# A change to a kernel

A Trainium2 kernel in Tile. Each change is traced through the code before it is run; then its result is given, and at the end why.

## The inputs

From the reference program:

~~~python
kernel_name = 'mk_gps_d2_gnn_r16_a85ec9'
~~~

The reference program's inputs, by name, type and shape:

~~~text
x: float32 [3125, 256]
src: int32 [100000]
dst: int32 [100000]
L0_gnn_W: float32 [256, 256]
L0_gnn_b: float32 [256]
L0_gnn_bn_w: float32 [256]
L0_gnn_bn_b: float32 [256]
L0_mix_Wq: float32 [4, 256, 256]
L0_mix_Wk: float32 [4, 256, 256]
L0_mix_Wv: float32 [4, 256, 256]
L0_mix_Wo: float32 [4, 256, 256]
L0_mix_bo: float32 [4, 256]
L0_mix_ln1_g: float32 [4, 256]
L0_mix_ln1_b: float32 [4, 256]
L0_mix_W1: float32 [4, 256, 1024]
L0_mix_b1: float32 [4, 1024]
L0_mix_W2: float32 [4, 1024, 256]
L0_mix_b2: float32 [4, 256]
L0_mix_ln2_g: float32 [4, 256]
L0_mix_ln2_b: float32 [4, 256]
L0_ffn_W_gat: float32 [256, 16]
L0_ffn_att_src: float32 [4, 4]
L0_ffn_att_dst: float32 [4, 4]
L0_ffn_b_gat: float32 [16]
L0_ffn_ln_gamma: float32 [16]
L0_ffn_ln_beta: float32 [16]
L0_ffn_W1: float32 [4, 256, 512]
L0_ffn_b1: float32 [4, 512]
L0_ffn_W2: float32 [4, 512, 256]
L0_ffn_b2: float32 [4, 256]
L0_ffn_edge_index: int32 [2, 65536]
L1_gnn_W1a: float32 [256, 512]
L1_gnn_b1a: float32 [512]
L1_gnn_W1b: float32 [512, 512]
L1_gnn_b1b: float32 [512]
L1_gnn_W2a: float32 [512, 512]
L1_gnn_b2a: float32 [512]
L1_gnn_W2b: float32 [512, 256]
L1_gnn_b2b: float32 [256]
L1_gnn_eps1: float32 []
L1_gnn_eps2: float32 []
L1_mix_Wqkv: float32 [1536, 256]
L1_mix_Wout: float32 [256, 512]
L1_mix_bout: float32 [256]
L1_ffn_gamma: float32 [256]
L1_ffn_beta: float32 [256]
L1_ffn_Wr: float32 [256, 8]
L1_ffn_br: float32 [8]
L1_ffn_W1: float32 [8, 256, 512]
L1_ffn_b1: float32 [8, 512]
L1_ffn_W2: float32 [8, 512, 256]
L1_ffn_b2: float32 [8, 256]
~~~

## The kernel

This version passes the check below. Parts that the changes do not touch are left out, as marked.

~~~python
from contextlib import ExitStack
import concourse.bass as bass
import concourse.tile as tile
from concourse import mybir
from concourse.masks import make_identity
from concourse._compat import with_exitstack
F32 = mybir.dt.float32
BF16 = mybir.dt.bfloat16
I32 = mybir.dt.int32
AF = mybir.ActivationFunctionType
OP = mybir.AluOpType
AX = mybir.AxisListType
PSUM = bass.MemoryType.PSUM
DRAM = bass.MemoryType.DRAM
P = 128
N = 3125
D = 256
NT = 25
NG = 7
# ... lines 20 to 24 left out
NST = (2 * N + EX * (SLOT - 1)) // SLOT
# ... lines 26 to 36 left out
WIDE = 8
TAIL = 2 * WIDE
ALONE = 12 * WIDE
HELD = 8
PACE = 1.05
COLS = 32
CLR = 3056
# ... lines 44 to 65 left out
def tile_gps(ctx: ExitStack, tc: tile.TileContext, a, out):
    nc = tc.nc
    V, S, G, T = nc.vector, nc.scalar, nc.gpsimd, nc.tensor
    const = ctx.enter_context(tc.tile_pool(name="const", bufs=1))
    small = ctx.enter_context(tc.tile_pool(name="small", bufs=2))
    work = ctx.enter_context(tc.tile_pool(name="work", bufs=2))
    dram = ctx.enter_context(tc.tile_pool(name="dram", bufs=1, space=DRAM))
    def ctile(shape, name, dt=F32):
        return const.tile(shape, dt, name=name, tag=name)
    ident = ctile([P, P], "ident")
    make_identity(nc, ident)
# ... lines 77 to 97 left out
    xs = ctile([P, NT, D], "xs")
    xn_d = dram.tile([N, D], F32, name="xn_d")
    xf_d = dram.tile([P, 2, N], F32, name="xf_d")
    AT = dram.tile([P * CLR * 25], F32, name="AT")
    A1 = dram.tile([P * CLR * 25], BF16, name="A1")
    C2 = dram.tile([P * CLR * 25], F32, name="C2")
# ... lines 104 to 108 left out
    AT2 = AT[0:NN].rearrange("(r c) -> r c", c=N)
    A12 = A1[0:NN].rearrange("(r c) -> r c", c=N)
    C22 = C2[0:NN].rearrange("(r c) -> r c", c=N)
    def rsqrt(var, r, shape):
        k = 1
        for s in shape:
            k *= s
        def t_(nm, dt=F32):
            return small.tile([P, k], dt, name=nm, tag=f"{nm}_{k}")
        v, h, y, z = t_("rs_v"), t_("rs_h", I32), t_("rs_y"), t_("rs_z")
        vv = v[:r]
        if len(shape) == 2:
            vv = vv.rearrange("p (a b) -> p a b", a=shape[0])
        V.tensor_scalar(vv, var, EPS, None, op0=OP.add)
        V.tensor_scalar(h[:r], v[:r].bitcast(I32), 1, None, op0=OP.logical_shift_right)
        V.tensor_scalar(y[:r].bitcast(I32), h[:r], -1.0, 1597463007.0, op0=OP.mult, op1=OP.add)
        for _ in range(3):
            V.scalar_tensor_tensor(z[:r], y[:r], -0.5, y[:r], op0=OP.mult, op1=OP.mult)
            V.tensor_tensor(z[:r], z[:r], v[:r], op=OP.mult)
            V.scalar_tensor_tensor(y[:r], z[:r], 1.5, y[:r], op0=OP.add, op1=OP.mult)
        return y
    def ln_stats(xaps, r):
        k = len(xaps)
        mv = small.tile([P, 4, 2], F32, name="ln_mv", tag="ln_mv")
        for j, x in enumerate(xaps):
            st = small.tile([P, 6], F32, name="ln_st", tag="ln_st", bufs=4)
            V.bn_stats(st[:r], x)
            V.bn_aggr(mv[:r, j, :], st[:r])
        rstd = rsqrt(mv[:r, :k, 1], r, [k])
# ... lines 138 to 147 stand in the diff
    def transposed(ps, outT, naps, r, g=None, b=None, tag="tr", bufs=2):
        n = (len(naps) - 1) * P + r
        for c in range(2):
            p = ps.tile([P, 512], F32, name="tr", tag=tag, bufs=bufs)
            for j, x in enumerate(naps):
                T.transpose(p[:, j * P:j * P + r], x[:, c * P:(c + 1) * P], ident[:r, :r])
            if g is not None:
                S.activation(outT[:, c, :n], p[:, :n], AF.Identity, scale=g[c], bias=b[c])
            elif c:
                S.activation(outT[:, c, :n], p[:, :n], AF.Copy)
            else:
                V.tensor_copy(outT[:, c, :n], p[:, :n])
    def load_rows(dst, src, g, eng=None):
        eng = eng or nc.sync
        ts = tiles_of(g)
        if len(ts) == 4:
            eng.dma_start(dst, src[512 * g:512 * (g + 1), :].rearrange("(t p) d -> p t d", p=P))
        else:
            eng.dma_start(dst[:LAST, 0, :], src[512 * g:N, :])
    def store_rows(dst, src, g):
        ts = tiles_of(g)
        if len(ts) == 4:
            nc.sync.dma_start(dst[512 * g:512 * (g + 1), :].rearrange("(t p) d -> p t d", p=P), src)
        else:
            nc.sync.dma_start(dst[512 * g:N, :], src[:LAST, 0, :])
    def add_bias(p, r, row):
        T.matmul(p, lhsT=ones_row[0:1, :r], rhs=row, start=False, stop=True)
    def experts_hidden(ps, pool, w1, xT, n, nhb, bias, bufs=10):
        hid = []
        for hb in range(nhb):
# ... lines 178 to 182 left out
            S.activation(h[:, :n], ph[:, :n], AF.Gelu, bias=bias[hb])
            hid.append(h)
        return hid
    def chunks_of(used):
        out = [([1], False), ([WIDE - 1], False)] + [([WIDE], False)] * (HELD - 2)
        out += [([WIDE, WIDE], False)] * ((ALONE - WIDE * (HELD - 1)) // (2 * WIDE))
# ... lines 189 to 195 left out
    def keys(ep, ps, src, dst, n_edges, by_src, tag):
        rows, rest = n_edges // P, n_edges % P
        used = rows + (rest > 0)
        width = sum(sum(ws) for ws, _ in chunks_of(used)) if by_src else used
        nb = -(-width // P)
        key = ep.tile([P, nb * P], F32, name=f"key{tag}", tag=f"key{tag}")
        flat = dram.tile([nb * P * P], F32, name=f"keys_{tag}")
        with tc.tile_pool(name=f"eload{tag}", bufs=1) as lp:
            si = lp.tile([P, nb, P], I32, name=f"si{tag}", tag=f"si{tag}")
            di = lp.tile([P, nb, P], I32, name=f"di{tag}", tag=f"di{tag}")
            full, part = rows // P, rows % P
# ... lines 207 to 209 left out
            for t, s in ((si, src), (di, dst)):
                nc.sync.dma_start(t[:, :full, :], s[0:full * P * P].rearrange("(b r q) -> r b q", r=P, q=P))
                if part:
                    nc.sync.dma_start(t[:part, full, :], s[full * P * P:rows * P].rearrange("(r q) -> r q", q=P))
                if rest:
                    nc.sync.dma_start(t[part:part + 1, full, :rest],
                                      s[rows * P:n_edges].rearrange("(o f) -> o f", o=1))
            sf = lp.tile([P, nb, P], F32, name=f"sf{tag}", tag=f"sf{tag}")
            df = lp.tile([P, nb, P], F32, name=f"df{tag}", tag=f"df{tag}")
            kf = lp.tile([P, nb, P], F32, name=f"kf{tag}", tag=f"kf{tag}")
            V.tensor_scalar(sf, si, float(N - 1), None, op0=OP.min)
            V.tensor_copy(df, di)
            if by_src:
                V.scalar_tensor_tensor(kf, sf, float(N), df, op0=OP.mult, op1=OP.add)
            else:
                V.scalar_tensor_tensor(kf, df, float(N), sf, op0=OP.mult, op1=OP.add)
            V.tensor_scalar(df, df, float(N) - 0.5, BAD, op0=OP.is_gt, op1=OP.mult)
            V.tensor_tensor(kf, kf, df, op=OP.add)
            nc.sync.dma_start(flat.rearrange("(b r q) -> r b q", r=P, q=P), kf)
            for b in range(nb):
                p = ps.tile([P, P], F32, name="kt", tag="kt", bufs=2)
                T.transpose(p, kf[:, b, :], ident)
                V.tensor_copy(key[:, b * P:(b + 1) * P], p)
        return key, width, used, flat
    def split_rows(r):
        return [(0, r)] if r % 16 == 0 else [(0, r - r % 16), (r - r % 16, r)]
    class Edges:
        after = mybir.DependencyInfo(mybir.DependencyClass.Sync, mybir.DependencyReason.DATA)
        order = mybir.DependencyInfo(mybir.DependencyClass.NoSync, mybir.DependencyReason.DATA)
        def __init__(self, ep, w_before, dump, key, width, used, rows, mat, tag):
            self.ep, self.w_before, self.dump = ep, w_before, dump
            self.key, self.used, self.rows = key, used, rows
            self.flat = mat.rearrange("(n o) -> n o", o=1)
            self.val = ep.tile([P, width], F32, name=f"val{tag}", tag=f"val{tag}")
# ... lines 244 to 249 stand in the diff
            w = c1 - c0
            if w <= 0:
                return
            val, idx = self.val[:, c0:c1], self.idx[:, c0:c1]
            for c in range(c0, c1, win):
                k = min(win, c1 - c)
                if win == TAIL:
                    yield from self.prepare_tail(c, k)
                    self.made = c + k
                    if c + k < c1:
                        yield
# ... lines 261 to 269 stand in the diff
                    junk = ep.tile([P, WIDE * P], BF16, name="junk", tag="junk", bufs=2)
                    u = (WIDE - 1 - j) * P
                    V.scalar_tensor_tensor(junk[:, :k * P], self.kr[:, at:at + k * P], key[:, c + j:c + j + 1],
                                           self.w_before[:, u:u + k * P], op0=OP.is_equal, op1=OP.mult,
                                           accum_out=self.val[:, c + j:c + j + 1])
                self.made = c + k
                if c + k < c1 and (k > PAIR or (c + k - c0) % WIDE == 0):
                    yield
            kc = key[:, c0:c0 + w]
            dump = self.dump
            sel = small.tile([P, COLS], F32, name="e_sel", tag="e_sel")
            rel = small.tile([P, COLS], F32, name="e_rel", tag="e_rel")
            V.tensor_scalar(sel[:, :w], kc, float(NN), None, op0=OP.is_lt)
            V.scalar_tensor_tensor(sel[:, :w], val, BEFORE, sel[:, :w], op0=OP.is_lt, op1=OP.mult)
            V.tensor_tensor(rel[:, :w], kc, dump[:, :w], op=OP.subtract)
            V.tensor_tensor(rel[:, :w], rel[:, :w], sel[:, :w], op=OP.mult)
            V.tensor_tensor(idx, rel[:, :w], dump[:, :w], op=OP.add)
            yield
        def prepare_tail(self, c, k):
            ep, key = self.ep, self.key
            halves = [(h, min(WIDE, k - h)) for h in range(0, k, WIDE)]
            kr = []
            for h, w in halves:
                kr.append(ep.tile([P, WIDE * P], F32, name="kr", tag="kr", bufs=3))
                nc.sync.dma_start(kr[-1][:, :w * P], self.rows[(c + h) * P:(c + h + w) * P]
                                  .rearrange("(o f) -> o f", o=1).to_broadcast([P, w * P]))
            more = small.tile([P, TAIL], F32, name="e_more", tag="e_more")
            for j in range(k):
                for i, (h, w) in enumerate(halves):
                    junk = ep.tile([P, WIDE * P], BF16, name="junk", tag="junk", bufs=2)
                    if h <= j < h + WIDE:
                        u = (WIDE - 1 - (j - h)) * P
                        by = self.w_before[:, u:u + w * P]
                    else:
                        u = 0 if h < j else (2 * WIDE - 2) * P
                        by = self.w_before[:, None, u:u + P].to_broadcast([P, w, P])
                    out, kk = junk[:, :w * P], kr[i][:, :w * P]
                    if not h <= j < h + WIDE:
                        out, kk = (x.rearrange("p (b q) -> p b q", q=P) for x in (out, kk))
                    V.scalar_tensor_tensor(out, kk, key[:, c + j:c + j + 1], by, op0=OP.is_equal, op1=OP.mult,
# ... lines 310 to 314 left out
        def scatter(self, c, end, other=None):
            if c < self.used:
# ... lines 317 to 320 left out
                first, last = c == 0, c == self.used - 1
                if not first and not last:
                    for o in self.started:
                        tc.declare_no_dep(s.ins, o.ins, reason="no index twice in a window")
                if not first:
# ... lines 326 to 333 left out
    def both(ea, eb, clear_b):
        chunks = chunks_of(ea.used)
        for i, (ws, paired) in enumerate(chunks):
            if i == 0:
                for hs, _ in chunks[:HELD]:
                    yield from ea.prepare(sum(hs), hs[0])
                c = 0
            elif i >= HELD:
                c = ea.made
                yield from ea.prepare(sum(ws), ws[0])
            col = eb.made
            if paired:
                yield from eb.prepare(PAIR * len(ws), PAIR)
                for _ in clear_b:
                    pass
            for w in ws:
                ea.queued = []
                for j in range(w):
                    ea.scatter(c + j, j == w - 1, eb)
                c += w
                eb.queued = []
                if paired:
                    for j in range(PAIR):
                        eb.scatter(col + j, j == PAIR - 1 or col + j == 0, ea)
                    col += PAIR
        while eb.made < eb.width:
            c0 = eb.made
            yield from eb.prepare(COLS, TAIL)
            for c in range(c0, eb.made):
                eb.scatter(c, (c - c0) % TAIL == TAIL - 1 or c == eb.made - 1)
    edge_stack = ExitStack()
    ep = edge_stack.enter_context(tc.tile_pool(name="ep", bufs=1, side="right"))
    with ExitStack() as st:
        zero = ep.tile([P, CLR // 4], F32, name="zero", tag="zero")
        V.memset(zero, 0.0)
        def clear(mat):
            m = mat.rearrange("(p b f) -> p b f", p=P, f=CLR // 4)
            for b in range(25):
                nc.sync.dma_start(m[:, 4 * b:4 * b + 4, :], zero[:, None, :].to_broadcast([P, 4, CLR // 4]))
                yield
        def clear_own():
            yield from clear(C2)
            own = C2[0:N * (N + 1)].rearrange("(a b c) -> a b c", b=NT, c=N + 1)[:, :, 0:1]
            nc.sync.dma_start(own, each[:N // NT, :, :])
            yield
        each = ep.tile([P, NT, 1], F32, name="each", tag="each")
        V.memset(each, 1.0)
        first, later = clear(AT), clear_own()
        def steps(it, n):
            for _ in range(n):
                next(it, None)
        steps(first, 4)
        with tc.tile_pool(name="ps_keys", bufs=1, space=PSUM) as ps:
            key_a = keys(ep, ps, a["src"], a["dst"], E0, True, "a")
            steps(first, 3)
# ... lines 389 to 395 stand in the diff
        V.memset(strip[:, 0, :], BEFORE)
        V.memset(strip[:, 1:3, :], 1.0)
        G.affine_select(out=strip[:, 1, :], in_=strip[:, 1, :], compare_op=OP.is_ge, fill=BEFORE, base=0,
                        pattern=[[-1, P]], channel_multiplier=1)
        w_before = ps.tile([P, 2048], BF16, name="w_before", tag="w_before", bufs=1)
        for b in range(2 * WIDE - 1):
            T.transpose(w_before[:, b * P:(b + 1) * P], strip[:, (b >= WIDE - 1) + (b >= WIDE), :], ident_b)
        dumpf = ep.tile([P, COLS], F32, name="dump", tag="dump")
        G.iota(dumpf, pattern=[[P, COLS]], base=NN, channel_multiplier=1, allow_small_or_imprecise_dtypes=True)
        def layer_weights(l):
            wqkv = mw.tile([P, 2, 768], F32, name="wqkv", tag="wqkv")
            nc.sync.dma_start(wqkv, a["mix_wqkv"][l])
            wo = mw.tile([P, 2, D], F32, name="wo", tag="wo")
            nc.sync.dma_start(wo, a["mix_wo"][l])
            w1 = mw.tile([P, 2, 1024], F32, name="w1", tag="w1")
            nc.sync.dma_start(w1, a["mix_w1"][l])
            w2 = mw.tile([P, 8, D], F32, name="w2", tag="w2")
            nc.sync.dma_start(w2, a["mix_w2"][l])
            rows = mw.tile([1, 2 * D], F32, name="rows", tag="rows")
            nc.sync.dma_start(rows, a["mix_rows"][l:l + 1, :])
            return wqkv, wo, w1, w2, rows
# ... lines 417 to 435 stand in the diff
            steps(later, 1)
            share += PACE * n
            while share >= 1.0:
                share -= 1.0
                next(behind, None)
        scale = 32.0 ** -0.25
        for l in range(LAYERS):
            wqkv, wo, w1, w2, rows = weights[l] if l in weights else layer_weights(l)
            kmax = mp.tile([P, D], F32, name="kmax", tag="kmax")
            for g in range(NG):
# ... lines 446 to 452 stand in the diff
                transposed(ps, hT, nx, r, [fcol("ln1_g", 2 * l + c) for c in range(2)],
                           [fcol("ln1_b", 2 * l + c) for c in range(2)])
                for j, t in enumerate(ts):
                    pqk = ps.tile([P, 512], F32, name="mm", tag="mm", bufs=2)
                    pv = ps.tile([P, D], F32, name="o", tag="o", bufs=2)
                    for k in range(2):
                        h = hT[:, k, j * P:j * P + r]
                        T.matmul(pqk[:r], lhsT=h, rhs=wqkv[:, k, 0:512], start=(k == 0), stop=(k == 1))
                    for k in range(2):
                        h = hT[:, k, j * P:j * P + r]
                        T.matmul(pv[:r], lhsT=h, rhs=wqkv[:, k, 512:768], start=(k == 0), stop=(k == 1))
                    qmax = small.tile([P, 8], F32, name="qmax", tag="qmax")
                    q3 = pqk[:r, 0:D].rearrange("p (h d) -> p h d", d=32)
                    V.tensor_reduce(qmax[:r], q3, axis=AX.X, op=OP.max)
                    V.tensor_tensor(Q[:r, t, :].rearrange("p (h d) -> p h d", d=32), q3,
                                    qmax[:r, :, None].to_broadcast([r, 8, 32]), op=OP.subtract)
                    S.activation(K[:r, t, :], pqk[:r, D:2 * D], AF.Copy)
                    S.activation(Vt[:r, t, :], pv[:r], AF.Copy)
                    if t == 0:
                        V.tensor_copy(kmax, K[:, 0, :])
                    else:
                        V.tensor_tensor(kmax[:r], kmax[:r], K[:r, t, :], op=OP.max)
                    beside()
            pt = ps.tile([P, 512], F32, name="tr", tag="tr", bufs=2)
            kmT = small.tile([P, 2], F32, name="kmT", tag="kmT")
            for c in range(2):
                T.transpose(pt[:, c * P:(c + 1) * P], kmax[:, c * P:(c + 1) * P], ident)
            V.tensor_reduce(kmT, pt[:, :D].rearrange("p (c n) -> p c n", c=2), axis=AX.X, op=OP.max)
            pb = ps.tile([P, 512], F32, name="tr", tag="tr", bufs=2)
            for c in range(2):
                T.transpose(pb[:, c * P:(c + 1) * P], kmT[:, c:c + 1].to_broadcast([P, P]), ident)
            kmb = mp.tile([P, D], F32, name="kmb", tag="kmb")
            V.tensor_copy(kmb, pb[:, :D])
            for g in range(NG):
                ts = tiles_of(g)
                r, n = rows_of(ts[-1]), len(ts)
                kg, qg = K[:r, ts[0]:ts[0] + n, :], Q[:r, ts[0]:ts[0] + n, :]
                V.tensor_tensor(kg, kg, kmb[:r, None, :].to_broadcast([r, n, D]), op=OP.subtract)
                S.activation(kg, kg, AF.Exp, scale=scale)
                S.activation(qg, qg, AF.Exp, scale=scale)
# ... lines 493 to 496 left out
                V.tensor_tensor(q3, q3, qsum[:r, :8 * n, None].to_broadcast([r, 8 * n, 32]), op=OP.mult)
            pc = ps.tile([P, 512], F32, name="mm", tag="mm", bufs=2)
            for b in range(2):
                for t in range(NT):
                    r = rows_of(t)
                    T.matmul(pc[:, b * P:(b + 1) * P], lhsT=Vt[:r, t, b * P:(b + 1) * P],
                             rhs=K[:r, t, b * P:(b + 1) * P], start=(t == 0), stop=(t == NT - 1))
            for b in range(2):
                for t in range(NT):
                    r = rows_of(t)
                    T.matmul(pc[:, D + b:D + b + 1], lhsT=K[:r, t, b * P:(b + 1) * P],
                             rhs=ones_col[:r], start=(t == 0), stop=(t == NT - 1))
            ctxT = mp.tile([P, 2, P], F32, name="ctxT", tag="ctxT")
            V.tensor_tensor(ctxT, pc[:, :D].rearrange("p (b n) -> p b n", b=2),
                            masks[32][:, None, :].to_broadcast([P, 2, P]), op=OP.mult)
            ksum = small.tile([P, 2], F32, name="ksum", tag="ksum")
            V.reciprocal(ksum, pc[:, D:D + 2])
            cw = mp.tile([P, 2, D], F32, name="cw", tag="cw")
            for b in range(2):
                po = ps.tile([P, D], F32, name="o", tag="o", bufs=2)
                T.matmul(po, lhsT=ctxT[:, b, :], rhs=wo[:, b, :], start=True, stop=True)
                V.tensor_scalar(cw[:, b, :], po, ksum[:, b:b + 1], None, op0=OP.mult)
            for g in range(NG):
                ts = tiles_of(g)
                r = rows_of(ts[-1])
                n = cols_of(g)
                qT = work.tile([P, 2, 512], F32, name="qT", tag="hT")
                transposed(ps, qT, [Q[:r, t, :] for t in ts], r)
                for j, t in enumerate(ts):
                    po = ps.tile([P, D], F32, name="o", tag="o", bufs=2)
                    for b in range(2):
                        T.matmul(po[:r], lhsT=qT[:, b, j * P:j * P + r], rhs=cw[:, b, :],
                                 start=(b == 0), stop=False)
# ... lines 530 to 536 stand in the diff
                hid = experts_hidden(ps, mp, w1, hT, n, 8, [fcol("mix_b1", 8 * l + i) for i in range(8)])
                for j, t in enumerate(ts):
                    po = ps.tile([P, D], F32, name="o", tag="o", bufs=2)
                    for hb in range(8):
                        T.matmul(po[:r], lhsT=hid[hb][:, j * P:j * P + r], rhs=w2[:, hb, :],
                                 start=(hb == 0), stop=False)
                    add_bias(po[:r], r, rows[0:1, D:2 * D])
                    V.tensor_tensor(xs[:r, t, :], xs[:r, t, :], po[:r], op=OP.add)
                    beside(2)
        for _ in behind:
            pass
    def aggregate(ps, ap, X, nfb, self_id, passes, done, most, shared):
        for groups in passes:
            c0, c1 = 512 * groups[0], min(N, 512 * (groups[-1] + 1))
            bank, acc = None, {}
            for i, g in enumerate(groups):
                if g == shared:
                    bank = ps.tile([P, nfb, P], F32, name="agb", tag="agb", bufs=1)
                for fb in range(nfb):
                    acc[fb, i] = (bank[:, fb, :] if g == shared else
                                  ps.tile([P, 512], F32, name=f"ag{fb}_{i}", tag=f"ag{fb}_{i}", bufs=1))
            for s in range(NT):
                r = rows_of(s)
                ch = ap.tile([P, 512 * 3 + cols_of(NG - 1)], F32, name="ch", tag="ch", bufs=3)
                for q0, q1 in split_rows(r):
# ... lines 562 to 584 left out
    with ExitStack() as st:
        gp = st.enter_context(tc.tile_pool(name="gnn0", bufs=1))
# ... lines 587 to 594 left out
        with tc.tile_pool(name="ps_g0", bufs=1, space=PSUM) as ps:
            def done0(i, g, fb, p, n):
                if fb:
                    S.activation(aT[:, fb, 512 * g:512 * g + n], p[:, :n], AF.Copy)
                    for hb in range(2):
                        py = ps.tile([P, 512], F32, name="py", tag="py", bufs=1)
# ... lines 601 to 603 left out
                        S.activation(yT[:, hb, 512 * g:512 * g + n], py[:, :n], AF.Identity,
                                     bias=fcol("gnn_b", hb))
# ... lines 606 to 610 left out
            aggregate(ps, gp, xn, 2, ident, [[0, 1, 2], [3, 4, 5, 6]], done0, most, NG - 1)
            V.tensor_reduce(most_p, most, axis=AX.X, op=OP.max)
        with tc.tile_pool(name="ps_g0b", bufs=1, space=PSUM) as ps:
# ... lines 614 to 616 left out
            rstd = rsqrt(mv[:, :, 1], P, [2])
# ... lines 618 to 620 left out
            V.tensor_tensor(sc, rstd, fm[:, wat:wat + 2], op=OP.mult)
            V.tensor_tensor(sh, mv[:, :, 0], sc, op=OP.mult)
            V.tensor_tensor(sh, fm[:, bat:bat + 2], sh, op=OP.subtract)
            for g in range(NG):
                ts = tiles_of(g)
                r, n = rows_of(ts[-1]), cols_of(g)
                xg = work.tile([P, 4, D], F32, name="xg", tag="rows")
                load_rows(xg, a["x"], g)
                V.tensor_tensor(xs[:r, ts[0]:ts[-1] + 1, :], xs[:r, ts[0]:ts[-1] + 1, :], xg[:r, :len(ts), :],
# ... lines 630 to 633 left out
                for j, t in enumerate(ts):
                    p = ps.tile([P, D], F32, name="trb", tag="trb", bufs=4)
                    for hb in range(2):
                        T.transpose(p[:r, hb * P:(hb + 1) * P], yT[:, hb, t * P:t * P + r], ident)
                    V.tensor_tensor(xs[:r, t, :], xs[:r, t, :], p[:r], op=OP.add)
    tc.no_sync_barrier()
    def gates(gp, s, ne, tag, nt=NT, r=P, bufs=1):
# ... lines 641 to 645 left out
        for e in range(ne):
            if e:
                V.tensor_tensor(cmp[:, :, :e], s[:, :, :e], s[:, :, e:e + 1].to_broadcast([r, nt, e]), op=OP.is_ge)
            V.tensor_tensor(cmp[:, :, e:], s[:, :, e:], s[:, :, e:e + 1].to_broadcast([r, nt, ne - e]), op=OP.is_gt)
            V.tensor_reduce(rank[:, :, e], cmp, axis=AX.X, op=OP.add)
        V.tensor_reduce(top, s, axis=AX.X, op=OP.max)
        V.tensor_tensor(cmp, s, top[:, :, None].to_broadcast([r, nt, ne]), op=OP.subtract)
        S.activation(cmp, cmp, AF.Exp)
# ... lines 654 to 656 left out
        V.tensor_reduce(top, gt, axis=AX.X, op=OP.add)
        V.reciprocal(top, top)
        V.tensor_tensor(gt, gt, top[:, :, None].to_broadcast([r, nt, ne]), op=OP.mult)
        return gt, rank
    with ExitStack() as st:
        fp = st.enter_context(tc.tile_pool(name="ffn0", bufs=1))
# ... lines 663 to 674 left out
        def experts():
            for e in range(4):
# ... lines 677 to 680 left out
                for g in range(NG):
# ... lines 682 to 687 left out
                    for j, t in enumerate(ts):
# ... lines 689 to 692 left out
                        S.activation(yo[:r, j, :], po[:r], AF.Copy)
# ... lines 694 to 697 left out
        with ExitStack() as st2:
            ps = st2.enter_context(tc.tile_pool(name="ps_gat", bufs=1, space=PSUM))
            xp = st2.enter_context(tc.tile_pool(name="experts", bufs=1))
            beside0 = experts()
            ap = st2.enter_context(tc.tile_pool(name="gatp", bufs=1))
            wgat = ap.tile([P, 2, 16], F32, name="wgat", tag="wgat")
            nc.sync.dma_start(wgat, a["w_gat"])
            for g in range(NG):
                ts = tiles_of(g)
                r = rows_of(ts[-1])
                nx = work_rows(len(ts), r)
                normed(nx, [xs[:r, t, :] for t in ts], r)
                hT = work.tile([P, 2, 512], F32, name="hT", tag="hT")
                transposed(ps, hT, nx, r)
# ... lines 712 to 718 left out
            for nm in ("att_src", "att_dst"):
                tmp = ap.tile([P, NT, 16], F32, name="atmp", tag="atmp")
                V.tensor_tensor(tmp, hg, bcast(nm)[:, None, :].to_broadcast([P, NT, 16]), op=OP.mult)
                V.tensor_reduce(att[nm].rearrange("p t h -> p (t h)"), tmp.rearrange("p t (h e) -> p (t h) e", e=4),
                                axis=AX.X, op=OP.add)
            for g in range(NG):
                p = ps.tile([P, 512], F32, name="tr", tag="tr", bufs=2)
                for j, t in enumerate(tiles_of(g)):
                    r = rows_of(t)
                    T.transpose(p[:4, j * P:j * P + r], att["att_src"][:r, t, :], ident[:r, :r])
                n = cols_of(g)
                asT = ap.tile([4, 512], F32, name="asT", tag="rowsT", bufs=2)
                S.activation(asT[:, :n], p[:4, :n], AF.Copy)
# ... lines 732 to 741 left out
            for h in range(4):
                nc.sync.dma_start(asb[:, h, :], as_d[h:h + 1, :].to_broadcast([P, N]))
# ... lines 744 to 746 left out
            ap = st2.enter_context(tc.tile_pool(name="gat0", bufs=1, reuse_waits="tile"))
            for g in range(NG):
                ts = tiles_of(g)
                for t in ts:
# ... lines 751 to 754 left out
                    for i, (c0, c1) in enumerate(((0, MID), (MID, N))):
                        w = c1 - c0
                        pen = ap.tile([P, MID], F32, name="pen", tag="pen", bufs=2)
                        S.activation(pen[:r, :w], cnt[:r, c0:c1], AF.Relu, scale=MASKED, bias=big[:r])
                        for h in range(4):
                            junk = ap.tile([P, MID], F32, name="am", tag="am", bufs=1)
                            V.tensor_tensor_reduce(out=junk[:r, :w], in0=asb[:r, h, c0:c1], in1=pen[:r, :w], scale=1.0,
# ... lines 762 to 779 left out
                for j in range(k):
                    T.transpose(p[:9, j * P:j * P + r], pq[:r, j, :], ident[:r, :r])
                pqT = rp.tile([9, 512], F32, name="pqT", tag="rowsT", bufs=2)
                S.activation(pqT[:, :n], p[:9, :n], AF.Copy)
# ... lines 784 to 786 left out
        with ExitStack() as st2:
            ps = st2.enter_context(tc.tile_pool(name="ps_gat1", bufs=1, space=PSUM))
            ap = st2.enter_context(tc.tile_pool(name="gat1", bufs=1, reuse_waits="tile"))
# ... lines 790 to 792 left out
            T.transpose(p[:1, :P], most_p, ident)
# ... lines 794 to 796 left out
            def copy_counts(after):
                b = next(copies, None) if after else None
                if b is not None:
                    d = G.dma_start(out=A1.rearrange("(p f) -> p f", p=P)[:, CLR * b:CLR * (b + 1)],
                                    in_=AT.rearrange("(p f) -> p f", p=P)[:, CLR * b:CLR * (b + 1)])
                    tc.add_manual_dep(d.ins, after.ins.name, Edges.after, reason="beside the second pass")
# ... lines 803 to 806 left out
            rows = ap.tile([4, D], F32, name="f0rows", tag="f0rows")
            nc.sync.dma_start(rows, a["f0_rows"].rearrange("o (e d) -> (o e) d", d=D))
# ... lines 809 to 812 left out
            def logits(g, s, state):
# ... lines 814 to 817 left out
                if s == 0:
                    pq = ap.tile([P, 7, 1024], F32, name="pqb", tag="pqb", bufs=2)
                    nc.sync.dma_start(pq[:, :, :n], pq_d[2:9, q0:q0 + n].rearrange("(o k) n -> o k n", o=1)
                                      .to_broadcast([P, 7, n]))
# ... lines 822 to 824 left out
                    for h in range(2):
                        for c in range(0, n, 512):
                            m = min(512, n - c)
                            T.matmul(pb[:, h, c:c + m], lhsT=ident[:2, h:h + 1].to_broadcast([2, P]),
                                     rhs=pr[:, c:c + m], start=True, stop=True)
                    state["rows"] = pq, pb
# ... lines 831 to 840 left out
                pq, pb = state["rows"]
                ex = ap.tile([P, 4, 1024], F32, name="ex", tag="ex", bufs=4)
                for h in range(4):
                    e, sc = ex[:r, h, :n], as8[:r, s, h:h + 1]
                    if h < 2:
                        S.activation(e, pq[:r, 2 + h, :n], AF.Relu, bias=sc)
                        G.tensor_tensor(e, e, pq[:r, h, :n], op=OP.add)
                    elif h == 2 and s % 2:
                        S.activation(e, pq[:r, 6, :n], AF.Relu, bias=as2[:r, s, 0:1])
# ... lines 850 to 853 left out
            def terms(g, s, ex, cd, state):
# ... lines 855 to 858 left out
                for h in (3, 0, 1, 2) if s % 2 else (2, 3, 0, 1):
                    sc = as2[:r, s, 1:2] if h == 2 and s % 2 else as6[:r, s, h:h + 1]
                    S.activation(ex[:r, h, :n], ex[:r, h, :n], AF.Exp, bias=sc)
                for c, m, some in halves(ts):
                    ct = ptile()
                    for j, t in enumerate(some):
                        q = rows_of(t)
                        T.transpose(ct[:r, j * P:j * P + q], cd[:q, t - ts[0], i * P:i * P + r], ident[:q, :q])
                    e4 = ex[:r, :, c:c + m]
                    V.scalar_tensor_tensor(e4, e4, 1.0, ct[:r, None, :m].to_broadcast([r, 4, m]), op0=OP.min, op1=OP.mult)
# ... lines 869 to 885 left out
            def weighed(g):
# ... lines 887 to 891 left out
                S.activation(num[:, :n], state["sums"][:, :n], AF.Copy)
                for c, m, some in halves(ts):
                    q = len(some)
                    yield "behind"
                    p = ptile()
                    for j in range(q):
                        T.transpose(p[:r, P * j:P * j + P], num[:, c + j * P:c + j * P + r], ident)
# ... lines 899 to 903 left out
                    V.tensor_tensor(agg[:r, some[0]:some[-1] + 1, :].rearrange("p t (h e) -> p t h e", e=4),
                                    p5[:, :, :, 0:4], den[:r, :q, :, None].to_broadcast([r, q, 4, 4]), op=OP.mult)
# ... lines 906 to 913 left out
                def brow(nm):
                    return bcast(nm)[:r, None, :].to_broadcast([r, k, 16])
                def wide_of(x, w=16):
                    return x[:, :, None].to_broadcast([r, k, w])
# ... lines 918 to 931 left out
                for _ in range(3):
# ... lines 933 to 935 left out
                    S.activation(z, z, AF.Copy, scale=-0.5, bias=1.5)
# ... lines 937 to 946 left out
                X.tensor_tensor(diff, score[:, :, None, :].to_broadcast([r, k, 4, 4]),
                                score[:, :, :, None].to_broadcast([r, k, 4, 4]), op=OP.subtract)
# ... lines 949 to 955 left out
                S.activation(cmp, cmp, AF.Exp)
# ... lines 957 to 964 left out
                def load(t):
                    y = work.tile([P, 4, D], F32, name="y", tag="rows")
# ... lines 967 to 969 left out
                def diagonals(t):
                    dg = ap.tile([P, 4, P], F32, name="dg", tag="dg", bufs=2)
                    X.tensor_tensor(dg[:r, :, :r], ident[:r, None, :r].to_broadcast([r, 4, r]),
                                    gt[:, t - ts[0], :, None].to_broadcast([r, 4, r]), op=OP.mult)
# ... lines 974 to 976 left out
                for c, m, some in halves(ts):
                    yield "behind"
                    p = ptile()
                    for j, t in enumerate(some):
                        T.transpose(p[:4, j * P:j * P + r], gt[:, t - ts[0], :], ident[:r, :r])
                    yield "ahead"
                    gT = ap.tile([4, 512], F32, name="gTs", tag="gTs")
                    S.activation(gT[:, :m], p[:4, :m], AF.Copy)
                    for j, t in enumerate(some):
                        yield "behind"
# ... lines 987 to 993 left out
                        T.matmul(po[:r, :D], lhsT=gT[:, j * P:j * P + r], rhs=rows, start=False, stop=True)
                        yield "ahead"
                        V.tensor_tensor(xs[:r, t, :], xs[:r, t, :], po[:r, :D], op=OP.add)
# ... lines 997 to 1001 left out
            for x in [(g, s) for g in (3, 0, 1, 2) for s in range(NT)] + [None]:
# ... lines 1003 to 1008 left out
                for later in terms(*x, state):
                    kept.append(later)
                    if len(kept) > 1:
                        kept.pop(0)()
                step("behind")
# ... lines 1014 to 1020 left out
    moe = ctx.enter_context(tc.tile_pool(name="moe", bufs=1))
# ... lines 1022 to 1024 left out
    V.tensor_scalar(nxt, ei, float(CAP), None, op0=OP.mult)
    def router(ps, moe):
# ... lines 1027 to 1042 left out
        def route(g):
# ... lines 1044 to 1046 left out
            nx = [rb[:r, j, :D] for j in range(k)]
            normed(nx, [xs[:r, t, :] for t in ts], r)
            normed(nx, nx, r)
            yield
            hT = work.tile([P, 2, 512], F32, name="hT", tag="hT")
            transposed(ps, hT, nx, r, [fcol("gamma", c) for c in range(2)], [fcol("beta", c) for c in range(2)], tag="mm", bufs=3)
# ... lines 1053 to 1075 left out
            for i in range(2):
# ... lines 1077 to 1081 left out
                if i == 0:
                    V.tensor_tensor(sel, oh, ei[:r, None, :].to_broadcast([r, k, EX]), op=OP.mult)
# ... lines 1084 to 1093 left out
            for j, t in enumerate(ts):
                p = ps.tile([P, 512], F32, name="mm", tag="mm", bufs=3)
                T.transpose(p[:EX, :r], gt[:, j, :], ident[:r, :r])
                gT = moe.tile([EX, P], F32, name="r_gT", tag="r_gT", bufs=2)
                S.activation(gT[:, :r], p[:EX, :r], AF.Copy)
                po = ps.tile([P, 512], F32, name="mm", tag="mm", bufs=3)
                T.matmul(po[:r, :D], lhsT=gT[:, :r], rhs=b2, start=True, stop=True)
                V.tensor_tensor(xs[:r, t, :], xs[:r, t, :], po[:r, :D], op=OP.add)
            store_rows(out, xs[:, ts[0]:ts[-1] + 1, :], g)
        return route
    def tables(tp, tag, whole, sure=None):
# ... lines 1105 to 1111 left out
        first = ttile([P, NST], "first")
# ... lines 1113 to 1117 left out
        V.tensor_scalar(nti, nti, 8, None, op0=OP.logical_shift_right)
# ... lines 1119 to 1124 left out
        V.tensor_tensor(past, num[:, :, None].to_broadcast([P, NST, EX]), cum[:, None, :].to_broadcast([P, NST, EX]),
                        op=OP.is_ge)
        V.tensor_reduce(te, past, axis=AX.X, op=OP.add)
        V.tensor_tensor(tmp, past, nt[:, None, :].to_broadcast([P, NST, EX]), op=OP.mult)
        V.tensor_reduce(first, tmp, axis=AX.X, op=OP.add)
        V.tensor_tensor(first, num, first, op=OP.subtract)
        V.scalar_tensor_tensor(off, te, float(CAP // SLOT), first, op0=OP.mult, op1=OP.add)
        V.tensor_scalar(te, te, float(EX - 1), None, op0=OP.min)
        V.tensor_tensor(tmp, te[:, :, None].to_broadcast([P, NST, EX]), ei[:, None, :].to_broadcast([P, NST, EX]),
                        op=OP.is_equal)
        if sure:
            V.tensor_tensor(past, tmp, sure["done"][:, None, :].to_broadcast([P, NST, EX]), op=OP.mult)
            V.tensor_reduce(first, past, axis=AX.X, op=OP.add)
            V.tensor_tensor(off, off, first, op=OP.add)
# ... lines 1139 to 1152 left out
        for h in range(4):
            V.tensor_tensor(past, tmp, bb[:, h, :][:, None, :].to_broadcast([P, NST, EX]), op=OP.mult)
# ... lines 1155 to 1162 left out
    def expert_tiles(fp, ps, todo):
        def fetch(tab, i, xr):
# ... lines 1165 to 1181 left out
            for k in range(2):
                for c in range(2):
                    T.transpose(p[:, k, c * P:(c + 1) * P], xr[:, c, k * P:(k + 1) * P], ident)
            xT = fp.tile([P, 2, SLOT], F32, name="xT", tag="xT", bufs=2)
            for k in range(2):
                S.activation(xT[:, k, :], p[:, k, :], AF.Identity, scale=fcol("gamma", k), bias=fcol("beta", k))
# ... lines 1188 to 1208 left out
    def parts(pool, x, xb):
        r, w = x.shape
        rest = pool.tile([P, w], F32, name="rest", tag="rest", bufs=3)[:r]
        S.activation(xb[:, 0, :], x, AF.Copy)
        G.tensor_tensor(rest, x, xb[:, 0, :], op=OP.subtract)
        S.activation(xb[:, 1, :], rest, AF.Copy)
        G.tensor_tensor(xb[:, 2, :], rest, xb[:, 1, :], op=OP.subtract)
    def sums(ps, ap, Xb, nfb, passes, done, shared=None):
        for groups in passes:
# ... lines 1218 to 1226 left out
            for s in range(NT):
# ... lines 1228 to 1231 left out
                for fb in range(nfb):
                    for i in range(3):
                        for g in groups:
                            n, at = cols_of(g), 512 * g - c0
                            first = s == 0 and i == 0 and (g != shared or fb == 0)
                            last = s == NT - 1 and i == 2 and (g != shared or fb == nfb - 1)
                            T.matmul(acc[fb, g][:, :n], lhsT=Xb[:r, s, i, fb * P:(fb + 1) * P],
                                     rhs=ch[:r, at:at + n], start=first, stop=last, skip_group_check=g == shared)
# ... lines 1240 to 1266 left out
    with ExitStack() as st:
        sums_stack = st.enter_context(ExitStack())
# ... lines 1269 to 1273 left out
        with ExitStack() as st2:
            gp = st2.enter_context(tc.tile_pool(name="l1", bufs=1))
            xnT = gp.tile([P, 2, N], F32, name="xnT", tag="xnT")
            with ExitStack() as st4:
                xp = st4.enter_context(tc.tile_pool(name="l1x", bufs=1))
                xb = xp.tile([P, NT, 3, D], BF16, name="xb", tag="xb")
                with ExitStack() as st3:
                    qp = st3.enter_context(tc.tile_pool(name="l1m", bufs=1))
                    ps = st3.enter_context(tc.tile_pool(name="ps_l1m", bufs=1, space=PSUM))
# ... lines 1283 to 1289 left out
                    for q in range(0, sv.shape[1], 14):
                        nc.sync.dma_start(sv[:, q:q + 14, :], blank[:, None, :].to_broadcast([P, 14, XW]))
# ... lines 1292 to 1296 left out
                    V.tensor_tensor(w3, w3, wm[:, :, None].to_broadcast([P, 32, 64]), op=OP.subtract)
                    pd = ps.tile([P, 512], F32, name="dots", tag="dots")
                    def kv_of(g):
                        ts = tiles_of(g)
                        r = rows_of(ts[-1])
                        nx = work_rows(len(ts), r)
                        normed(nx, [xs[:r, t, :] for t in ts], r)
                        for t, x in zip(ts, nx):
                            parts(qp, x, xb[:r, t])
                        transposed(ps, xnT[:, :, 512 * g:512 * g + cols_of(g)], nx, r)
                        kvs = []
                        var = small.tile([P, 64], F32, name="kv_v", tag="kv_v")
                        for j, t in enumerate(ts):
                            kv = qp.tile([P, 2, 512], F32, name="kv", tag="kv", bufs=8)
                            sq = qp.tile([P, 16, 64], F32, name="kv_sq", tag="kv_sq", bufs=2)
                            for i in range(2):
# ... lines 1313 to 1316 left out
                                if i:
                                    S.activation(kv[:r, i, :], pk[:r], AF.Copy)
                                else:
                                    V.tensor_copy(kv[:r, i, :], pk[:r])
                                S.activation(sq[:r, 8 * i:8 * i + 8, :], pk[:r].rearrange("p (h d) -> p h d", d=64),
# ... lines 1322 to 1325 left out
                    def dots_of(ts, r, kvs, var):
                        n = len(ts)
                        V.tensor_scalar(var[:r, :16 * n], var[:r, :16 * n], 1.0 / 64, None, op0=OP.mult)
                        rstd = rsqrt(var[:r, :16 * n], r, [16 * n])
                        r3 = rstd[:r].rearrange("p (t h) -> p t h", h=16)
                        by = small.tile([P, 4, 8], F32, name="kv_by", tag="kv_by")
                        V.tensor_tensor(by[:r, :n], r3[:, :, 0:8], r3[:, :, 8:16], op=OP.mult)
                        for j, t in enumerate(ts):
                            kv = kvs[j]
                            k3 = kv[:r, 0, :].rearrange("p (h d) -> p h d", d=64)
                            V.tensor_tensor(k3, k3, by[:r, j, :, None].to_broadcast([r, 8, 64]), op=OP.mult)
# ... lines 1337 to 1352 left out
                    V.tensor_tensor(dT, pd.rearrange("p (b n) -> p b n", b=4),
                                    masks[64][:, None, :].to_broadcast([P, 4, P]), op=OP.mult)
                    dw = qp.tile([P, 4, D], F32, name="dw", tag="dw")
                    for b in range(4):
                        pk = ps.tile([P, 512], F32, name="pk", tag="pk", bufs=4)
                        T.matmul(pk[:, :D], lhsT=dT[:, b, :], rhs=wout[:, b, :], start=True, stop=True)
                        S.activation(dw[:, b, :], pk[:, :D], AF.Copy, scale=1.0 / N)
# ... lines 1360 to 1366 left out
                    nc.sync.dma_start(rows2, a["l1_rows"].rearrange("o (k d) -> o k d", d=D).to_broadcast([P, 2, D]))
                    V.tensor_tensor(rows2[:, 0, :], rows2[:, 0, :], rows2[:, 1, :], op=OP.add)
                    for t in range(NT):
# ... lines 1370 to 1374 left out
                        V.tensor_tensor(xs[:r, t, :], xs[:r, t, :], pk[:r, :D], op=OP.add)
                        V.tensor_tensor(xs[:r, t, :], xs[:r, t, :], rows2[:r, 0, :], op=OP.add)
# ... lines 1377 to 1379 left out
                with tc.tile_pool(name="ps_l1s", bufs=1, space=PSUM) as ps:
# ... lines 1381 to 1384 left out
                with tc.tile_pool(name="ps_l1r", bufs=1, space=PSUM) as ps, if_more():
                    residue(ps, xp, xb, 2, add1)
            hp = sums_stack.enter_context(tc.tile_pool(name="l1h", bufs=1, side="right"))
            Hb = hp.tile([P, NT, 3, 512], BF16, name="Hb", tag="Hb")
            with ExitStack() as st4:
                qp = st4.enter_context(tc.tile_pool(name="l1a", bufs=1))
                ps = st4.enter_context(tc.tile_pool(name="ps_l1a", bufs=1, space=PSUM))
# ... lines 1392 to 1396 left out
                nc.sync.dma_start(b1b, a["b1b"].to_broadcast([P, 512]))
                for g in range(NG):
                    n = cols_of(g)
                    hid = []
                    for hb in range(4):
# ... lines 1402 to 1406 left out
                        S.activation(h[:, :n], ph[:, :n], AF.Relu, bias=fcol("b1a", hb))
                        hid.append(h)
                    for j, t in enumerate(tiles_of(g)):
# ... lines 1410 to 1419 left out
                        for fb in range(4):
                            T.transpose(p[:, fb, :r], h[:r, fb * P:(fb + 1) * P], ident[:r, :r])
# ... lines 1422 to 1424 left out
        with ExitStack() as st3:
            qp = st3.enter_context(tc.tile_pool(name="l1b", bufs=1))
# ... lines 1427 to 1430 left out
            def add2(g, fb, p, n):
                h = work.tile([P, 512], F32, name="re_h", tag="rows")
# ... lines 1433 to 1435 left out
            with (tc.tile_pool(name="l1t", bufs=1) as rp, tc.tile_pool(name="ps_l1t", bufs=1, space=PSUM) as ps,
                  if_more()):
                residue(ps, rp, Hb, 4, add2)
            ps = st3.enter_context(tc.tile_pool(name="ps_l1b", bufs=1, space=PSUM))
            own, sure = {}, []
            route = router(ps, qp)
            def dense(g):
                n, aT = cols_of(g), own[g]
                hid = []
                for hb in range(4):
# ... lines 1446 to 1450 left out
                    S.activation(h[:, :n], ph[:, :n], AF.Relu, bias=fcol("b2a", hb))
                    hid.append(h)
                for j, t in enumerate(tiles_of(g)):
# ... lines 1454 to 1458 left out
                    V.tensor_tensor(xs[:r, t, :], xs[:r, t, :], po[:r, :D], op=OP.add)
# ... lines 1460 to 1470 left out
            with tc.tile_pool(name="l1s", bufs=1) as ap, tc.tile_pool(name="ps_l1s", bufs=1, space=PSUM) as pa:
                sums(pa, ap, Hb, 4, [[NG - 2, NG - 1]] + [[g] for g in range(NG - 2)], done2, shared=NG - 1)
            sums_stack.close()
            fp = ctx.enter_context(tc.tile_pool(name="ffn1", bufs=1, side="right"))
            pf = ctx.enter_context(tc.tile_pool(name="ps_f1", bufs=1, space=PSUM, side="right"))
# ... lines 1476 to 1482 left out
            steps = route(NG - 3)
            next(steps)
            for n in (2, 2):
                for _ in range(n):
                    next(tile_of)
                next(steps)
# ... lines 1489 to 1492 left out
            next(steps, None)
# ... lines 1494 to 1561 left out
~~~

## The check

Each version is built for the chip and then run in the instruction-level simulator with its race detector on. The run must end, and the outputs must be finite and agree with the reference within bounds. A version can fail by a data race, a semaphore race, a deadlock, NaN or inf, wrong values, a read of memory that it has not written, or a refusal by the build. The simulator fills memory that was never written with NaN and refuses most reads of bytes that still belong to an earlier tile. Tile gives a tile its slot at its first write; tiles of one tag take their slots in the order in which the code first writes them, while other ready work may be reordered; a deadlock over slots is found when the kernel is built.

## Change 1, to the kernel above

~~~diff
--- before.py
+++ after.py
@@ -138,10 +138,13 @@
         nmr = small.tile([P, 4], F32, name="ln_nmr", tag="ln_nmr")
         V.scalar_tensor_tensor(nmr[:r, :k], mv[:r, :k, 0], -1.0, rstd[:r, :k], op0=OP.mult, op1=OP.mult)
         return rstd, nmr
-    def normed(outs, xaps, r):
+    def normed(outs, xaps, r, scalar=False):
         rstd, nmr = ln_stats(xaps, r)
         for j, (o, x) in enumerate(zip(outs, xaps)):
-            V.tensor_scalar(o, x, rstd[:r, j:j + 1], nmr[:r, j:j + 1], op0=OP.mult, op1=OP.add)
+            if scalar:
+                S.activation(o, x, AF.Identity, scale=rstd[:r, j:j + 1], bias=nmr[:r, j:j + 1])
+            else:
+                V.tensor_scalar(o, x, rstd[:r, j:j + 1], nmr[:r, j:j + 1], op0=OP.mult, op1=OP.add)
     def work_rows(k, r):
         w = work.tile([P, 4, D], F32, name="rows", tag="rows")
         return [w[:r, j, :] for j in range(k)]
@@ -244,6 +247,7 @@
             self.idx = key[:, :].bitcast(I32)
             self.before, self.started, self.queued = [], [], []
             self.width, self.made, self.have = width, 0, (0, 0)
+            self.ps = None
         def prepare(self, cols, win):
             ep, key = self.ep, self.key
             c0, c1 = self.made, min(self.made + cols, self.width)
@@ -261,9 +265,14 @@
                     continue
                 if c + k > self.have[1]:
                     m = min(win if WIDE % win else WIDE, self.width - c)
-                    self.kr = ep.tile([P, WIDE * P], F32, name="kr", tag="kr", bufs=3)
-                    nc.sync.dma_start(self.kr[:, :m * P], self.rows[c * P:(c + m) * P]
-                                      .rearrange("(o f) -> o f", o=1).to_broadcast([P, m * P]))
+                    if self.ps:
+                        self.kr = self.ps.tile([P, WIDE * P], F32, name="krp", tag="krp", bufs=3)
+                        for j in range(m):
+                            T.transpose(self.kr[:, j * P:(j + 1) * P], key[:, c + j:c + j + 1].to_broadcast([P, P]), ident)
+                    else:
+                        self.kr = ep.tile([P, WIDE * P], F32, name="kr", tag="kr", bufs=3)
+                        nc.sync.dma_start(self.kr[:, :m * P], self.rows[c * P:(c + m) * P]
+                                          .rearrange("(o f) -> o f", o=1).to_broadcast([P, m * P]))
                     self.have = (c, c + m)
                 at = (c - self.have[0]) * P
                 for j in range(k):
@@ -389,7 +398,7 @@
             key_b = keys(ep, ps, a["esrc"], a["edst"], E1, False, "b")
         mp = st.enter_context(tc.tile_pool(name="mix", bufs=1))
         mw = st.enter_context(tc.tile_pool(name="mixw", bufs=1))
-        ps = st.enter_context(tc.tile_pool(name="ps_mix", bufs=1, space=PSUM))
+        ps = st.enter_context(tc.tile_pool(name="ps_before", bufs=1, space=PSUM))
         ident_b = ep.tile([P, P], BF16, name="ident_b", tag="ident_b")
         V.tensor_copy(ident_b, ident)
         strip = ep.tile([P, 3, P], BF16, name="strip", tag="strip")
@@ -417,19 +426,23 @@
         Q = mp.tile([P, NT, D], F32, name="Q", tag="Q")
         K = mp.tile([P, NT, D], F32, name="K", tag="K")
         Vt = mp.tile([P, NT, D], F32, name="Vt", tag="Vt")
-        behind = both(Edges(ep, w_before, dumpf, *key_a, AT, "a"), Edges(ep, w_before, dumpf, *key_b, C2, "b"), later)
-        for i in range(HELD):
-            steps(behind, 1)
-            steps(first, 2)
+        ea = Edges(ep, w_before, dumpf, *key_a, AT, "a")
+        behind = both(ea, Edges(ep, w_before, dumpf, *key_b, C2, "b"), later)
+        steps(first, 25)
         for g in range(NG):
             load_rows(K[:, 4 * g:4 * g + len(tiles_of(g)), :], a["x"], g)
-        steps(first, 25)
+        weights = {0: layer_weights(0)}
+        with tc.tile_pool(name="ps_held", bufs=1, space=PSUM) as ea.ps:
+            ea.w_before = ep.tile([P, 2048], BF16, name="kr_w", tag="kr", bufs=3)
+            S.activation(ea.w_before, w_before, AF.Copy)
+            steps(behind, HELD)
+            ea.ps, ea.w_before = None, w_before
+        ps = st.enter_context(tc.tile_pool(name="ps_mix", bufs=1, space=PSUM))
         steps(behind, 1)
-        weights = {0: layer_weights(0)}
         for g in range(NG):
             ts = tiles_of(g)
             r = rows_of(ts[-1])
-            normed([xs[:r, t, :] for t in ts], [K[:r, t, :] for t in ts], r)
+            normed([xs[:r, t, :] for t in ts], [K[:r, t, :] for t in ts], r, scalar=True)
         share = 0.0
         def beside(n=1):
             nonlocal share
@@ -446,7 +459,7 @@
                 ts = tiles_of(g)
                 r = rows_of(ts[-1])
                 nx = work_rows(len(ts), r)
-                normed(nx, [xs[:r, t, :] for t in ts], r)
+                normed(nx, [xs[:r, t, :] for t in ts], r, scalar=True)
                 if l == 0:
                     store_rows(xn_d, xs[:, ts[0]:ts[-1] + 1, :], g)
                 hT = work.tile([P, 2, 512], F32, name="hT", tag="hT")
@@ -530,7 +543,7 @@
                     add_bias(po[:r], r, rows[0:1, 0:D])
                     V.tensor_tensor(xs[:r, t, :], xs[:r, t, :], po[:r], op=OP.add)
                 nx = work_rows(len(ts), r)
-                normed(nx, [xs[:r, t, :] for t in ts], r)
+                normed(nx, [xs[:r, t, :] for t in ts], r, scalar=True)
                 hT = work.tile([P, 2, 512], F32, name="hT", tag="hT")
                 transposed(ps, hT, nx, r, [fcol("ln2_g", 2 * l + c) for c in range(2)],
                            [fcol("ln2_b", 2 * l + c) for c in range(2)])
~~~

### Trace

1. The hunks in order.
   - `normed` gains `scalar=False`; when true, `S.activation(o, x, AF.Identity, scale=rstd, bias=nmr)` replaces the Vector `tensor_scalar`.
   - `Edges.__init__` gains `self.ps = None`.
   - `prepare`: with `self.ps` set, `self.kr` becomes a PSUM tile of tag `krp`, bufs 3, filled by `m` TensorE transposes of a broadcast key column. Otherwise the old `kr` DMA remains.
   - The pool that holds `w_before` is renamed `ps_before`.
   - `first` is now run out before `behind` starts. `weights` is loaded earlier. A pool `ps_held` is opened as `ea.ps`, and `ea.w_before` becomes an SBUF tile `kr_w` of tag `kr`, filled from PSUM `w_before`. `HELD` steps follow, then both attributes are reset and `ps_mix` is opened. The first `normed` loop gets `scalar=True`.
   - Two `normed` calls in the layer loop get `scalar=True`.

2. `normed` on the Scalar engine. It computes x*rstd + nmr, which is the Vector formula. The Trainium skill's ScalarE page gives `func(scale * in + bias)` with [128,1] pointer operands for both. `rstd[:r, j:j+1]` and `nmr[:r, j:j+1]` are fp32 [r,1], both written by Vector before use. Input and output are in SBUF (`K` to `xs`, `xs` to `nx`). Tile adds the cross-engine waits. Callers without the flag keep the Vector line. This closes.

3. PSUM banks. A bank is 2 KiB per partition. `w_before` is [P, 2048] BF16, 4096 B, 2 banks. `krp` is [P, 1024] F32, 4096 B, 2 banks, times 3 is 6 banks. The total is 8 of 8. `ps_keys` was closed by its `with`. After `ps_held` closes, `ps_mix` holds the printed tags `tr` 2, `mm` 2, `o` 2, one bank each, plus `w_before`'s 2: 8 banks. Previously those tiles all shared one pool with the same sum. The tag of `ph` stands in lines left out, but its demand does not change. Pools open and close in stack order.

4. The step count of `behind`. `chunks_of` begins `[1]`, `[7]`, then six of `[8]`, eight chunks in all, for 1 + 7 + 48 = 56 columns. In `both`, i == 0 runs `ea.prepare(sum(hs), hs[0])` for all eight. Each has one pass of `for c in range(c0, c1, win)`, so `c + k < c1` is false and only the final `yield` fires. That is eight yields, matching `steps(behind, HELD)` with HELD = 8. None of them scatters.
   The ninth step resumes with `ea.ps` None, issues the held scatters, then reaches `prepare(16, 8)` at c = 56. There `64 > self.have[1] = 56`, so a fresh `kr` is loaded by DMA. Is a PSUM `self.kr` read after `ps_held` closed? No: the test at c = 56 replaces it first.

5. Contents of `krp`. At c = 0, win = 1, `WIDE % 1` is 0, so m = 8 and columns 0..7 are transposed; `have = (0, 8)`. At c = 1, k = 7: `8 > 8` is false, `at` = 128, read 128..1023, all written. At c = 8: `16 > 8`, new tile; the last is c = 48, `have = (48, 56)`. Each output row f gets key[p] at column p, which is the flat row that the DMA broadcast gave.
   `idx` is `key` bitcast and overwrites columns as they finish. Could a transpose read an overwritten column? Columns 0..7 are transposed at c = 0, before column 0's `idx` write in program order, and later columns have not been made yet. Tile orders the write after that read. The transposes are fp32 in and fp32 out, each 512 B and inside one bank.

6. Operands of the held compare. `V.scalar_tensor_tensor(junk, self.kr, key, self.w_before...)` now has `self.kr` in PSUM. The Trainium skill's PSUM page says a second tensor input from PSUM is read as zeros. That is what `kr_w` avoids: `ea.w_before` is in SBUF for these steps. `eb` keeps PSUM `w_before` with SBUF `kr`, and `eb.prepare` is not reached in the eight steps. After the reset `ea` pairs PSUM `w_before` with SBUF `kr`. Closed.

7. The tile `kr_w`. Its 2048 × 2 B = 4096 B equals `kr`'s 1024 × 4 B, so the slot does not grow. Its first write precedes the later `kr` tiles, and its last readers are the held compares, which do not need a later `kr`. No slot cycle appears.

8. Who writes the bytes that `S.activation(ea.w_before, w_before, AF.Copy)` reads? The destination and source are whole tiles, 2048 columns. The writes of `w_before` are
   `for b in range(2 * WIDE - 1): T.transpose(w_before[:, b * P:(b + 1) * P], ...)`.
   With WIDE = 8 there are 15 trips: b = 0 writes 0..127, b = 7 writes 896..1023, b = 14 writes 1792..1919. Columns 1920..2047, the last 256 B of the second bank, get no write. No other printed line writes `w_before`.

9. Did anything read those columns earlier? In `prepare`, `u = (WIDE - 1 - j) * P` is at most 896 and `k * P` at most 1024, ending at 1920. In `prepare_tail` the same slice ends at 1920 at most, and the other branch reads columns 0 to 127 when `h < j`, otherwise `(2 * WIDE - 2) * P` = 1792 to 1920. So all printed reads stopped exactly at 1920, and the new copy is the first to read past it. A bf16 transpose of 128 columns is an even, aligned run, so it does not spill past 1919 either.

10. What do those 128 columns hold? They are either never-written PSUM, filled with NaN, or bytes of an earlier tile of a closed pool. The `kt` tiles of `ps_keys` fill only 512 B of a bank, so they do not reach that end; other earlier PSUM use may be in lines left out. In every case this is a read of bytes that `w_before` never wrote. The copied columns 1920..2047 of `kr_w` are never read by the held compares, whose slices also end at 1920, so result values would not suffer. The read itself is what the check names.

11. The remaining places. `steps(first, 25)` runs out the AT clear before any scatter is issued, an earlier place than before. `layer_weights(0)` uses `mw`, which is already open. `with ... as ea.ps` is a valid target, and `ident` in `prepare` is the fp32 identity of the enclosing function. None fails.

12. Weighing. The single fault is the full-tile copy of a `w_before` whose last block is unwritten. It is met on every schedule, before the first held compare, since the copy feeds them. Naming it as NaN on the way is the nearest alternative, if the fill is only noticed as a value; acceptance is possible if copying such bytes unused is tolerated. The forecast is a failure by a read of unwritten memory at `S.activation(ea.w_before, w_before, AF.Copy)`.

Verdict before the run: it reads memory that it has not written, or goes out of bounds (chance of passing: 14 in 100).

### Result

The version read memory that it had not written, or went out of bounds.

~~~text
RuntimeError: Attempt to read data for psum tensor w_before_212 (id: 12) accessed memory that's partially uninitialized
~~~

## Trying a fix

Steps 8 to 10 found this fault. The message's `w_before_212` is the PSUM tile whose 15 transposes end at column 1920, and the full copy into `kr_w` reads 2048. The repair must bound that copy at `(2 * WIDE - 1) * P` on both sides, where every later slice also ends.

~~~diff
--- before.py
+++ after.py
@@ -435,5 +435,6 @@
         with tc.tile_pool(name="ps_held", bufs=1, space=PSUM) as ea.ps:
             ea.w_before = ep.tile([P, 2048], BF16, name="kr_w", tag="kr", bufs=3)
-            S.activation(ea.w_before, w_before, AF.Copy)
+            w_cols = (2 * WIDE - 1) * P
+            S.activation(ea.w_before[:, :w_cols], w_before[:, :w_cols], AF.Copy)
             steps(behind, HELD)
             ea.ps, ea.w_before = None, w_before
~~~

The copy now reads columns 0 to 1919, which the 15 transposes write, and the held compares read no further. The slot size and the eight PSUM banks stay as they were. The remaining risk is a second fault that the stop hid: the order of slots of tag `kr`, the held compares with `krp` in PSUM, or the earlier clear and weight loads against lines left out. Steps 3 to 7 hold for the printed lines, so a pass is likely. Chance of passing: 84 in 100.

The patched version passed the check.

The run confirms that bounding the copy removes the refusal and that no second fault was hidden; the patched version was not run on a chip. The patch cures the stray read, adds no order and gives up only 128 unused columns. The first try's "where every later slice also ends" is false: slices end at or before column 1920, the first held one at 1024. Sizing both tiles to 1920 columns is another place to mend (not run).

## Why change 1 failed

The rule comes from the check: a ScalarE copy's read of bytes never written is refused, even when no later instruction uses the copied values. Before the change `w_before` was read only in slices chosen by `u`, all inside the transposed blocks, and that protected its unwritten tail.

Only the check objects. On a chip (not run), by the code, the stale columns would land in the tail of `kr_w`, which no printed compare reads.

The trace in hindsight. Step 8 decided it by counting blocks against the tile's width, and step 9 gave the furthest column that the earlier reads reach. Its "stopped exactly at 1920" is false, as is step 10's statement that the held slices "also end at 1920": 1920 is only the largest end, and many slices stop sooner. Step 10 left open whether an earlier tile had filled the tail; the message's "partially uninitialized" settles it as unwritten memory. Step 12's doubt about toleration of unused bytes is settled too: they are refused. Step 3's `ph` tag rests on left-out lines, and the `ps_held` arithmetic does not depend on it. The trace named no second fault, and the patched version showed none.

To carry over. When a change copies a whole tile that was formerly read only in slices, count the columns its writers fill, here 15 blocks of 128 against a width of 2048, before trusting the full-width read.
